# A change to a kernel

A Trainium2 kernel in raw Bass. Each change is traced through the code before it is run; then its result is given, and at the end why.

## The inputs

The reference program's inputs, by name, type and shape:

~~~text
x: float32 [8, 224, 512]
ctx_1024: float32 [8, 750, 512]
fside_1xSxS2_0: float32 [1, 224, 750]
mask_BxS2_bk0: bool [8, 750]
L0_xattn_in_proj_w: float32 [1536, 512]
L0_xattn_in_proj_b: float32 [1536]
L0_xattn_out_proj_w: float32 [512, 512]
L0_xattn_out_proj_b: float32 [512]
L0_ffn_prototypes: float32 [32, 512]
L0_ffn_B: float32 [32, 16, 512]
L0_ffn_A: float32 [32, 512, 16]
L0_ffn_bias: float32 [32, 512]
L0_ffn_temp: float32 []
~~~

## The kernel

This version passes the check below. Parts that the changes do not touch are left out, as marked.

~~~python
import itertools
import numpy as np
from contextlib import ExitStack
import concourse.bass as bass
from concourse import mybir
F32 = mybir.dt.float32
F32R = mybir.dt.float32r
U8 = mybir.dt.uint8
ALU = mybir.AluOpType
ACT = mybir.ActivationFunctionType
AX = mybir.AxisListType
P = 128
B, T, E = 8, 224, 512
S = 750
H, D = 16, 32
NP, RK = 32, 16
KT = E // P
HG = P // D
NG = H // HG
TC = 2
TW = T // TC
ST = 6
SW = S // ST
SH = (376, 374)
SO = (0, 376)
UG = HG * TC
UB = H * TC
SCALE = float(D) ** -0.5
EPS = 1e-5
FMAX = float(np.finfo(np.float32).max)
def apart(eng, passed):
    eng.sem_inc(passed, 1)
def layer_norm_stats(nc, eng, x, stats, mv, veps, sem, n, passed):
    apart(eng, passed)
    for c in range(TC):
        nc.vector.bn_stats(stats[:, c, :], x[:, c, :]).then_inc(sem, 1)
    eng.wait_ge(sem, n + 2)
    apart(eng, passed)
    for c in range(TC):
        nc.vector.bn_aggr(mv[:, c, :], stats[:, c, :]).then_inc(sem, 1)
    eng.wait_ge(sem, n + 4)
    return nc.vector.tensor_scalar(veps[:, :], mv[:, :, 1], EPS, None, ALU.add)
def rsqrt_refined(nc, eng, sd, veps, r, t, sem, n):
    nc.vector.reciprocal(r[:, :], sd[:, :]).then_inc(sem, 1)
    eng.wait_ge(sem, n + 1)
    nc.vector.tensor_tensor(t[:, 0, :], r[:, :], r[:, :], ALU.mult).then_inc(sem, 1)
    eng.wait_ge(sem, n + 2)
    nc.vector.tensor_tensor(t[:, 1, :], t[:, 0, :], veps[:, :], ALU.mult).then_inc(sem, 1)
    eng.wait_ge(sem, n + 3)
    nc.vector.tensor_scalar(t[:, 2, :], t[:, 1, :], -0.5, 1.5, ALU.mult, ALU.add).then_inc(sem, 1)
    eng.wait_ge(sem, n + 4)
    nc.vector.tensor_tensor(t[:, 3, :], t[:, 2, :], r[:, :], ALU.mult).then_inc(sem, 1)
    eng.wait_ge(sem, n + 5)
def cut(tensor, at, shape):
    flat = tensor[:, :, :].rearrange("p a b -> p (a b)")
    return flat[0:shape[0], at:at + shape[1] * shape[2]].rearrange("p (a b) -> p a b", a=shape[1])
HC = 376
HALF_AT = (0, S - HC)
K_AT = (0, 2)
UNITS = B * UB
BT = ST // 2
NSC = 3
NPB = 3
CHUNKS_AT = (20, 23, 26, 29, UB + 1, UB + 2, UB + 3, UB + 9, UB + 10, UB + 13, UB + 17, UB + 18)
EARLY = 3
OUT_AT = (8, 15, 22)
OUT_UNITS = tuple(tuple(u for u in range(first, first + 7) if u % UG != 1)[0:6] for first in OUT_AT)
SPLITS_AT = {5: 0, 11: 1, 19: 2, 26: 3}
BIASES_AT = {7: 0, 15: 1, 22: 2, 29: 3}
ATTENDED_AT = {2: 0, 9: 1, 17: 2, 24: 3}
MASKED = 2.0 ** 127
BIAS_MAX = 2.0 ** 126
KEYS, VALUES, QUERIES = "keys", "values", "queries"
KEY_TILES = [(KEYS, i) for i in range(2 * NG)]
VALUE_TILES = [(VALUES, s) for s in range(ST)]
QUERY_TILES = [(QUERIES, j) for j in range(NG // 2)]
FIRST_TILES = KEY_TILES + QUERY_TILES + VALUE_TILES
NEXT_TILES = [tile for half in range(2) for pair in itertools.zip_longest(
# ... lines 79 to 81 left out
NT = len(FIRST_TILES)
HALF_A_TILES = (2 * NG + NG // 2 + 3, 2 * NG)
STEPS = {KEYS: 3 * KT, VALUES: 3 * KT, QUERIES: 6 * KT}
WEIGHT = {KEYS: 171, VALUES: 231, QUERIES: 110}
X_AT = (4, 5)
def tiles_of(b):
    return FIRST_TILES if b == 0 else NEXT_TILES
def tile_ends(b):
    return list(itertools.accumulate(STEPS[kind] for kind, i in tiles_of(b)))
def tile_count(pos):
    b, n = divmod(pos, NT)
    kind = tiles_of(b)[n][0]
    a_batch = [k for k, i in FIRST_TILES].count(kind)
    return kind, b * a_batch + [k for k, i in tiles_of(b)[0:n + 1]].count(kind)
def step_shares(b):
    cost = [WEIGHT[kind] for kind, i in tiles_of(b) for m in range(STEPS[kind])]
    last = UB
# ... lines 99 to 111 left out
CUTS = [None] + [step_shares(b) for b in range(1, B)]
def key_staging(b, i):
    return (i % NG, i // NG) if b == 0 else (i % 2, 2 + NG * (b - 1) + i // 2)
def query_staging(b, j):
    return (1 - j, 0) if b == 0 else (0, 2 * b - 1 + j)
def ended(w, *pieces):
    b, u = w // UB + 1, w % UB
    if w < 0 or b >= B:
        return []
    cuts, ends = CUTS[b][u], tile_ends(b)
    return [(b, n) for n in range(NT) for p in pieces if cuts[p] < ends[n] <= cuts[p + 1]]
class Shared:
    def __init__(self, nc, ctx):
        def sb(name, shape, dt=F32):
            return ctx.enter_context(nc.sbuf_tensor(name, shape, dt))
# ... lines 127 to 134 left out
        self.v_first = sb("v_first", [P, ST, E])
        self.x1_first = cut(self.v_first, 0, [TW, EARLY * TC, E])
        self.at_hi = sb("at_hi", [P, KT, T], F32R)
        self.at_lo = sb("at_lo", [P, KT, T], F32R)
        self.bo_row = sb("bo_row", [TW, E])
        self.xb = sb("xb", [TW, TC, E])
        self.at_loaded = ctx.enter_context(nc.semaphore("at_loaded"))
        self.xr_loaded = ctx.enter_context(nc.semaphore("xr_loaded"))
        self.bo_loaded = ctx.enter_context(nc.semaphore("bo_loaded"))
        self.at_hi_ready = ctx.enter_context(nc.semaphore("at_hi_ready"))
        self.at_ready = ctx.enter_context(nc.semaphore("at_ready"))
        self.xb_ready = ctx.enter_context(nc.semaphore("xb_ready"))
        self.o_ready = ctx.enter_context(nc.semaphore("o_ready"))
        self.x1_ready = ctx.enter_context(nc.semaphore("x1_ready"))
        self.y2_ready = ctx.enter_context(nc.semaphore("y2_ready"))
        self.attn_stored = [ctx.enter_context(nc.semaphore(f"attn_stored{p}")) for p in range(2)]
def load_attended(eng, sh, x, attn_t, b, at_loaded, xr_loaded):
    eng.dma_start(sh.at_in, attn_t[b].rearrange("(g p) t -> p g t", p=P)).then_inc(at_loaded, 16)
    eng.dma_start(sh.x_res, x[b].rearrange("(c t) e -> t c e", c=TC)).then_inc(xr_loaded, 16)
def split_attended(eng, sh, part, at_loaded, loads, b, passed):
    hi, lo = part
    eng.wait_ge(at_loaded, 16 * loads)
    apart(eng, passed)
    eng.tensor_scalar(hi[:, :, :], sh.at_in, 1.0, 0.0, ALU.mult, ALU.add).then_inc(sh.at_hi_ready, 1)
    eng.wait_ge(sh.at_hi_ready, b + 1)
    eng.tensor_tensor(lo[:, :, :], sh.at_in, hi[:, :, :].bitcast(F32), ALU.subtract).then_inc(sh.at_ready, 1)
def add_output_bias(eng, sh, xr_loaded, loads):
    eng.wait_ge(xr_loaded, 16 * loads)
    for c in range(TC):
        last = eng.tensor_tensor(sh.xb[:, c, :], sh.x_res[:, c, :], sh.bo_row[:, :], ALU.add)
    last.then_inc(sh.xb_ready, 1)
def weave(nc, x, ctx_t, bias, mask, w_in_t, b_in, bv, b_out, scratch, attn_t, w_dram, sh):
    with ExitStack() as ctx:
        def sb(name, shape, dt=F32):
            return ctx.enter_context(nc.sbuf_tensor(name, shape, dt))
        def sem(name):
            return ctx.enter_context(nc.semaphore(name))
        def ps(name, shape):
            return ctx.enter_context(nc.psum_tensor(name, shape, F32))
# ... lines 174 to 176 left out
        NBLK = 3
        MROW = NBLK * D
# ... lines 179 to 283 left out
            def load_half(b, f):
                eng.dma_start(ctx_raw[:, :, :],
                              ctx_t[b, :, HALF_AT[f]:HALF_AT[f] + HC].rearrange("(k p) s -> p k s", p=P))\
                   .then_inc(ctx_loaded[f], 16)
            def load_x(b):
                eng.dma_start(x_in[:, :, :], x[b].rearrange("(c t) e -> t c e", c=TC)).then_inc(x_loaded, 16)
# ... lines 290 to 325 left out
            def store_attn(n):
                b, g = divmod(n, NG)
                eng.wait_ge(attn_ready, n + 1)
                eng.dma_start(attn_t[b, g * P:(g + 1) * P, :], attn[n % 2][:, :]).then_inc(attn_stored[n % 2], 16)
# ... lines 330 to 395 left out
        def _(eng):
# ... lines 397 to 400 left out
            def split(b, f, k):
                src = ctx_raw[:, k, :]
                eng.wait_ge(ctx_loaded[f], 16 * b)
                if k == 0:
                    eng.wait_ge(acc_ready, NT * (b - 1) + (HALF_A_TILES[b > 1] if f == 0 else NT))
                eng.tensor_scalar(ctx_hi[f][:, k, :], src, 1.0, 0.0, ALU.mult, ALU.add).then_inc(ctx_hi_done[f], 1)
                eng.wait_ge(ctx_hi_done[f], KT * b + k + 1)
                eng.tensor_tensor(ctx_lo[f][:, k, :], src, ctx_hi[f][:, k, :].bitcast(F32), ALU.subtract)\
                   .then_inc(ctx_ready[f], 1)
            def widen(n):
                eng.wait_ge(rsum_ready, n + 1)
                if n:
                    eng.wait_ge(out_ready, n)
                eng.tensor_copy(rsum_wide[:, :, :, :],
                                rsum[:, :].rearrange("t (c r) -> t c r", c=TC).unsqueeze(3)
                                .broadcast_to([TW, TC, HG, D])).then_inc(rsum_wide_ready, 1)
            def load_weights(i):
                j, k = divmod(i, KT)
                if i >= 2:
                    eng.wait_ge(wf_lo_done, i - 1)
                eng.dma_start(wf_stage[i % 2], w_dram[j][k * P:(k + 1) * P, :]).then_inc(wf_loaded[i % 2], 16)
            def split_weights(i):
                j, k = divmod(i, KT)
                eng.wait_ge(wf_loaded[i % 2], 16 * (i // 2 + 1))
                eng.tensor_scalar(w_hi[j][:, k, :], wf_stage[i % 2], 1.0, 0.0, ALU.mult, ALU.add)\
                   .then_inc(wf_hi_done, 1)
                eng.wait_ge(wf_hi_done, i + 1)
                eng.tensor_tensor(w_lo[j][:, k, :], wf_stage[i % 2], w_hi[j][:, k, :].bitcast(F32), ALU.subtract)\
                   .then_inc(wf_lo_done, 1)
            def root(b):
                eng.wait_ge(veps_ready, b + 1)
                eng.tensor_tensor(rstd[:, :], veps[:, :], halves[:, :], ALU.pow).then_inc(root_ready, 1)
# ... lines 433 to 502 left out
            def high_x(b, c, src):
                if b and c == 0:
                    eng.wait_ge(acc_ready, NT * (b - 1) + NT)
                eng.wait_ge(xt_ps_ready, TC * b + c + 1)
                nc.scalar.activation(xt_hi[:, :, c * TW:(c + 1) * TW],
                                     src[:, 0:KT * TW].rearrange("p (k t) -> p k t", k=KT),
                                     ACT.Copy).then_inc(xt_hi_ready, 1)
            def exp(w):
                eng.wait_ge(added, w + 1)
                nc.scalar.activation(scores[:, w % NSC, :], scores[:, w % NSC, :], ACT.Exp,
                                     bias=neg_max[:, w % UB:w % UB + 1], scale=-1.0,
                                     accum_out=sums[:, w % UB:w % UB + 1]).then_inc(exp_done, 1)
            def copy(w):
                q, h = divmod(w, HG)
                if h == 0 and q >= NPB:
                    eng.wait_ge(weigh_done, (q - NPB) // TC + 1)
                eng.wait_ge(prob_ready[1], w + 1)
                nc.scalar.activation(probs_sb[q % NPB][0:SW, h * ST + BT:(h + 1) * ST, :],
                                     prob_ps[1][0:SW, 0:BT * TW].rearrange("p (s t) -> p s t", s=BT),
                                     ACT.Copy).then_inc(prob_copied[1], 1)
            def sums_out(n):
                eng.wait_ge(out_ready, n + 1)
                nc.scalar.activation(rsum_t[:, :], out_ps[:, 256:256 + T], ACT.Copy).then_inc(rsum_t_ready, 1)
            def high_queries(k):
                eng.wait_ge(wq_loaded[k], 16)
                nc.scalar.activation(w_hi[0][:, k, :], w_stage[0][:, k, :], ACT.Copy, scale=-SCALE)\
                    .then_inc(wq_hi_ready, 1)
            def high_values(k):
                eng.wait_ge(wv_loaded[k], 16)
                nc.scalar.activation(w_hi[2][:, k, :], w_stage[2][:, k, :], ACT.Copy).then_inc(wv_hi_ready, 1)
# ... lines 533 to 579 left out
        def _(eng):
            def low_tile(b, n):
                kind, i = tiles_of(b)[n]
                src = acc[n % 2]
                if kind == KEYS:
# ... lines 585 to 587 left out
                    nc.vector.scalar_tensor_tensor(
                        k_lo[r][:, 0:SH[f]], src[:, 0:SH[f]], bias_col[:, NG + g:NG + g + 1],
                        k_hi[r][:, 0:SH[f]].bitcast(F32), ALU.add, ALU.subtract).then_inc(k_ready, 1)
                elif kind == VALUES:
                    if b >= 2:
# ... lines 593 to 600 left out
                else:
                    r, before = query_staging(b, i)
                    eng.wait_ge(q_hi_ready, NG * b + 2 * i + 2)
                    for m in range(2):
                        g = 2 * i + m
                        last = nc.vector.scalar_tensor_tensor(
                            q_lo[r][:, m, :], src[:, m * T:(m + 1) * T], nbq[:, g:g + 1],
                            q_hi[r][:, m, :].bitcast(F32), ALU.add, ALU.subtract)
                    last.then_inc(q_ready, 1)
            def low_x(b, c, src):
                eng.wait_ge(xt_hi_ready, TC * b + c + 1)
                nc.vector.tensor_tensor(xt_lo[:, :, c * TW:(c + 1) * TW],
                                        src[:, 0:KT * TW].rearrange("p (k t) -> p k t", k=KT),
                                        xt_hi[:, :, c * TW:(c + 1) * TW].bitcast(F32), ALU.subtract)\
                    .then_inc(xt_ready, 1)
            def x_stats(b, c):
                eng.wait_ge(x_loaded, 16 * (b + 1))
                nc.vector.bn_stats(stats[:, c, :], x_in[:, c, :]).then_inc(stat_step, 1)
            def x_variance(b):
                eng.wait_ge(stat_step, 2 * TC * b + TC)
                for c in range(TC):
                    nc.vector.bn_aggr(mv[:, c, :], stats[:, c, :]).then_inc(stat_step, 1)
                eng.wait_ge(stat_step, 2 * TC * (b + 1))
                nc.vector.tensor_scalar(veps[:, :], mv[:, :, 1], EPS, None, ALU.add).then_inc(veps_ready, 1)
            def residual(b, c):
                if c == 0:
                    eng.wait_ge(sh.xb_ready, b + 1)
                    eng.wait_ge(weigh_done, NG * (B - 1))
                eng.wait_ge(sh.o_ready, TC * b + c + 1)
                nc.vector.tensor_tensor(sh.x1_first[:, TC * b + c, :], acc[c][0:TW, :], sh.xb[:, c, :], ALU.add)\
                    .then_inc(sh.x1_ready, 1)
            def row_stats(c):
                eng.wait_ge(sh.x1_ready, c + 1)
                nc.vector.bn_stats(stats[:, c, :], sh.x1_first[:, c, :]).then_inc(stat_step, 1)
            def normalise_rows():
                eng.wait_ge(newton_step, 4 * B + 4)
                eng.wait_ge(wf_lo_done, len(w_dram) * KT)
                for c in range(TC):
                    last = nc.vector.tensor_scalar(sh.y2[:, c, :], sh.x1_first[:, c, :], mv[:, c, 0:1],
                                                   nwt[:, 3, c:c + 1], ALU.subtract, ALU.mult)
                last.then_inc(sh.y2_ready, 1)
            def newton(b):
                eng.wait_ge(root_ready, b + 1)
                nc.vector.tensor_tensor(nwt[:, 0, :], rstd[:, :], rstd[:, :], ALU.mult).then_inc(newton_step, 1)
                eng.wait_ge(newton_step, 4 * b + 1)
                nc.vector.tensor_tensor(nwt[:, 1, :], nwt[:, 0, :], veps[:, :], ALU.mult).then_inc(newton_step, 1)
                eng.wait_ge(newton_step, 4 * b + 2)
                nc.vector.tensor_scalar(nwt[:, 2, :], nwt[:, 1, :], -0.5, 1.5, ALU.mult, ALU.add)\
                    .then_inc(newton_step, 1)
                eng.wait_ge(newton_step, 4 * b + 3)
                nc.vector.tensor_tensor(nwt[:, 3, :], nwt[:, 2, :], rstd[:, :], ALU.mult).then_inc(newton_step, 1)
            def normalise(b, c):
                eng.wait_ge(newton_step, 4 * b + 4)
                nc.vector.tensor_scalar(x_in[:, c, :], x_in[:, c, :], mv[:, c, 0:1], nwt[:, 3, c:c + 1],
                                        ALU.subtract, ALU.mult).then_inc(xn_ready, 1)
            def low_queries(k):
                eng.wait_ge(wq_hi_ready, k + 1)
                nc.vector.scalar_tensor_tensor(w_lo[0][:, k, :], w_stage[0][:, k, :], -SCALE,
                                               w_hi[0][:, k, :].bitcast(F32), ALU.mult, ALU.subtract)\
                    .then_inc(wq_ready, 1)
            def low_values(k):
                eng.wait_ge(wv_hi_ready, k + 1)
                nc.vector.tensor_tensor(w_lo[2][:, k, :], w_stage[2][:, k, :], w_hi[2][:, k, :].bitcast(F32),
                                        ALU.subtract).then_inc(wv_ready, 1)
            def negate_bias(c):
                eng.wait_ge(bias_loaded, 16)
                nc.vector.tensor_scalar(neg_bias[:, c, :], neg_bias[:, c, :], -1.0, BIAS_MAX, ALU.mult, ALU.min)\
                    .then_inc(bias_ready, 1)
            def add(w):
                if w >= NSC:
                    eng.wait_ge(prob_ready[1], w - NSC + 1)
                eng.wait_ge(score_ready, w + 1)
                at = 786 * (w % 2)
                nc.vector.tensor_tensor_reduce(
                    out=scores[:, w % NSC, :], in0=score_ps[:, at:at + S], in1=neg_bias[:, w // HG % TC, :],
                    scale=1.0, scalar=FMAX, op0=ALU.add, op1=ALU.min,
                    accum_out=neg_max[:, w % UB:w % UB + 1]).then_inc(added, 1)
            def copy(w):
                q, h = divmod(w, HG)
                if h == 0 and q >= NPB:
                    eng.wait_ge(weigh_done, (q - NPB) // TC + 1)
                eng.wait_ge(prob_ready[0], w + 1)
                nc.vector.tensor_copy(probs_sb[q % NPB][0:SW, h * ST:h * ST + BT, :],
                                      prob_ps[0][0:SW, 0:BT * TW].rearrange("p (s t) -> p s t", s=BT))\
                    .then_inc(prob_copied[0], 1)
            def invert(n):
                eng.wait_ge(exp_done, UG * (n + 1))
                if n:
                    eng.wait_ge(rsum_wide_ready, n)
                g = n % NG
                nc.vector.reciprocal(rsum[:, :], sums[:, g * UG:(g + 1) * UG]).then_inc(rsum_ready, 1)
            def output(n):
                eng.wait_ge(rsum_t_ready, n + 1)
                eng.wait_ge(attn_stored[n % 2], 1 + 16 * (n // 2))
                nc.vector.tensor_tensor(attn[n % 2][:, :], out_ps[:, 0:T], rsum_t[:, :], ALU.mult)\
                    .then_inc(attn_ready, 1)
# ... lines 697 to 699 left out
            for k in range(KT):
                eng.wait_ge(wk_hi_ready, k + 1)
                nc.vector.tensor_tensor(w_lo[1][:, k, :], w_stage[1][:, k, :], w_hi[1][:, k, :].bitcast(F32),
                                        ALU.subtract).then_inc(wk_ready, 1)
                eng.wait_ge(ctx_hi_done[0], k + 1)
                nc.vector.tensor_tensor(ctx_lo[0][:, k, :], ctx_raw[:, k, :], ctx_hi[0][:, k, :].bitcast(F32),
                                        ALU.subtract).then_inc(ctx_ready[0], 1)
            eng.wait_ge(bias_col_loaded, 16)
            nc.vector.tensor_scalar(nbq[:, :], bias_col[:, 0:NG], -SCALE, None, ALU.mult).then_inc(nbq_ready, 1)
            eng.wait_ge(nbq_ready, 1)
            for n in range(NT):
# ... lines 711 to 722 left out
                if n < 2:
                    for k in range(2 * n, 2 * n + 2):
                        eng.wait_ge(ctx_hi_done[1], k + 1)
                        nc.vector.tensor_tensor(ctx_lo[1][:, k, :], ctx_raw_b[:, k, :],
                                                ctx_hi[1][:, k, :].bitcast(F32), ALU.subtract)\
                            .then_inc(ctx_ready[1], 1)
                if n in (2, 2 * NG + 4):
# ... lines 730 to 789 left out
        def _(eng):
# ... lines 791 to 793 left out
            PASSES = ((0, 0), (0, 1), (1, 0))
            def project_steps(b, m0, m1):
                first = 0
                for n, (kind, i) in enumerate(tiles_of(b)):
# ... lines 798 to 832 left out
                    first = end
            def project_out(n, m0, m1):
                for m in range(m0, m1):
                    c, r = divmod(m, 3 * NG)
                    k, (a, d) = r // 3, PASSES[r % 3]
                    if m == 0:
                        eng.wait_ge(sh.at_ready, n + 1)
                    if r == 0:
                        if n == 0:
                            kind, count = tile_count(NT * B - TC + c)
                            eng.wait_ge(evacuated[kind], count)
                        else:
                            eng.wait_ge(sh.x1_ready, TC * (n - 1) + c + 1)
                    last = nc.tensor.matmul(acc[c][0:TW, :], at_part[n % 2][a][:, k, c * TW:(c + 1) * TW],
                                            w_part[d][0][:, k, :], start=(r == 0), stop=(r == 3 * NG - 1))
                    if r == 3 * NG - 1:
                        last.then_inc(sh.o_ready, 1)
            def turn_x(b, c, dst):
                eng.wait_ge(xn_ready, TC * b + c + 1)
                for k in range(KT):
                    last = nc.tensor.transpose(dst[:, k * TW:(k + 1) * TW], x_in[:, c, k * P:(k + 1) * P],
                                               ident[0:TW, 0:TW])
                last.then_inc(xt_ps_ready, 1)
# ... lines 856 to 872 left out
            def turn(w, j):
                if j == 0:
                    eng.wait_ge(exp_done, w + 1)
                if w:
                    eng.wait_ge(prob_copied[j], w)
                for s in range(BT):
                    last = nc.tensor.transpose(prob_ps[j][0:SW, s * TW:(s + 1) * TW],
                                               scores[:, w % NSC, (BT * j + s) * SW:(BT * j + s + 1) * SW],
                                               ident[0:TW, 0:TW])
                last.then_inc(prob_ready[j], 1)
# ... lines 883 to 896 left out
            def turn_sums(n):
                eng.wait_ge(rsum_wide_ready, n + 1)
                for c in range(TC):
                    last = nc.tensor.transpose(out_ps[:, 256 + c * TW:256 + (c + 1) * TW],
                                               rsum_wide[:, c, :, :].rearrange("t r d -> t (r d)"),
                                               ident[0:TW, 0:TW])
                last.then_inc(out_ready, 1)
# ... lines 904 to 915 left out
            for w in range(UNITS + 2):
# ... lines 917 to 932 left out
                for n, step in out:
                    project_out(n, step, step + 2)
                if w < UNITS:
                    turn(w, 1)
                project_steps(b + 1, m[2], m[3])
                for n, step in out:
                    project_out(n, step + 2, step + 4)
                if u % UG == 1 and w > UG:
                    weigh(w // UG - 1)
                    turn_sums(w // UG - 1)
def finish(nc, x, attn_t, protos, protos_t, f_bias, temp, out, sh):
    with ExitStack() as ctx:
        def sb(name, shape, dt=F32):
            return ctx.enter_context(nc.sbuf_tensor(name, shape, dt))
        def sem(name):
            return ctx.enter_context(nc.semaphore(name))
        def ps(name, shape):
            return ctx.enter_context(nc.psum_tensor(name, shape, F32))
        PM = P // RK
        MT = NP // PM
# ... lines 953 to 958 left out
        p2 = sb("p2", [NP, 1])
        bst_raw = sb("bst_raw", [P, E])
        bst_hi = sb("bst_hi", [P, E], F32R)
        bst = sb("bst", [P, E], F32R)
        temp_col = sb("temp_col", [TW, 1])
        t_neg = sb("t_neg", [TW, 1])
# ... lines 965 to 968 left out
        at_ready, xb_ready = sh.at_ready, sh.xb_ready
        x1 = sb("x1", [TW, B - EARLY, TC, E])
        y2 = sh.y2
        yt_hi = sb("yt_hi", [P, KT, T], F32R)
# ... lines 973 to 990 left out
        wt = sb("wt", [TW, 2, TC])
        pick = sb("pick", [TW, 2, TC, NP])
        route = sb("route", [TW, TC, NP])
        route_st = sb("route_st", [TW, TC, 4, NP], F32R)
        route_wide = sb("route_wide", [TW, TC, NP, RK])
        route_t = sb("route_t", [P, T], F32R)
        h_sb = sb("h_sb", [P, MT, T])
        gated = sb("gated", [P, MT, T])
        g_hi = sb("g_hi", [P, MT, T], F32R)
        g_lo = sb("g_lo", [P, MT, T], F32R)
        y_out = [sb(f"y_out{c}", [TW, E]) for c in range(TC)]
        big = [ps(f"big{c}", [P, 512]) for c in range(TC)]
        tr = [ps(f"tr{c}", [P, 512]) for c in range(TC)]
        dot_ps = ps("dot_ps", [P, 512])
        route_ps = ps("route_ps", [P, 512])
        h_ps = [ps(f"h_ps{j}", [P, 512]) for j in range(2)]
        pt_loaded = sem("pt_loaded")
        protos_loaded = sem("protos_loaded")
        small_loaded = sem("small_loaded")
        bst_ready = sem("bst_ready")
        small_step = sem("small_step")
        small_ready = sem("small_ready")
        pt_ready = sem("pt_ready")
        p2_ready = sem("p2_ready")
        passed = sem("passed3")
        at_more_loaded = sem("at_more_loaded")
        xr_more_loaded = sem("xr_more_loaded")
        iota_ready = sem("iota_ready")
        o_ready, x1_ready, y2_ready = sh.o_ready, sh.x1_ready, sh.y2_ready
        ln_step = sem("ln_step3")
        veps_ready = sem("veps_ready3")
        sd_ready = sem("sd_ready3")
        x2_ready = sem("x2_ready")
        yt_ps_ready = sem("yt_ps_ready")
        yt_hi_ready = sem("yt_hi_ready")
        yt_ready = sem("yt_ready")
        dot_ps_ready = sem("dot_ps_ready")
        dot_ready = sem("dot_ready")
        dot_t_ready = sem("dot_t_ready")
        d2_ready = sem("d2_ready")
        dist_ready = sem("dist_ready")
# ... lines 1032 to 1051 left out
        TOPS = 10
        LAST = B - 1
        block = ctx.enter_context(nc.Block())
        @block.sync
        def _(eng):
            for started in (*y_stored,):
                eng.sem_inc(started, 1)
            def store(b):
                for c in range(TC):
                    eng.wait_ge(y_ready, 1 + TC * b + c + 1)
                    eng.dma_start(out[b, c * TW:(c + 1) * TW, :], y_out[c][:, :]).then_inc(y_stored[c], 16)
            eng.dma_start(pt_stage[:, :, :], protos_t.rearrange("(k p) n -> p k n", p=P)).then_inc(pt_loaded, 16)
            eng.dma_start(protos_sb[:, :], protos).then_inc(protos_loaded, 16)
            for r in range(4):
                eng.dma_start(bst_raw[r * NP:(r + 1) * NP, :], f_bias).then_inc(small_loaded, 16)
            eng.dma_start(temp_col[:, :], temp.partition_broadcast(TW)).then_inc(small_loaded, 16)
            for b in range(B):
                store(b)
# ... lines 1070 to 1072 left out
        def _(eng):
            eng.iota(iota[:, :], [[1, NP]], 0, 0, allow_small_or_imprecise_dtypes=True).then_inc(iota_ready, 1)
            def load(b):
                eng.wait_ge(at_ready, b)
                eng.wait_ge(xb_ready, b)
                load_attended(eng, sh, x, attn_t, b, at_more_loaded, xr_more_loaded)
            def split(b):
                eng.wait_ge(o_ready, TC * b)
                eng.wait_ge(y2_ready, b - EARLY)
                split_attended(eng, sh, (at_hi, at_lo), at_more_loaded, b - EARLY, b, passed)
                eng.wait_ge(x1_ready, TC * b)
                add_output_bias(eng, sh, xr_more_loaded, b - EARLY)
            for p in range(2):
                eng.wait_ge(sh.attn_stored[p], 1 + 16 * B * NG // 2)
            for b in range(EARLY + 1, B):
                load(b)
                split(b)
        @block.scalar
        def _(eng):
            for started in (wide_ready, g_hi_ready, x2_ready):
                eng.sem_inc(started, 1)
            def deviation(b):
                eng.wait_ge(veps_ready, b)
                nc.scalar.activation(sd[:, :], veps[:, :], ACT.Sqrt).then_inc(sd_ready, 1)
            def norm(b):
                eng.wait_ge(y2_ready, b + 1)
                for c in range(TC):
                    eng.wait_ge(yt_ps_ready, TC * b + c + 1)
                    nc.scalar.activation(yt_hi[:, :, c * TW:(c + 1) * TW],
                                         tr[c][:, 0:KT * TW].rearrange("p (k t) -> p k t", k=KT),
                                         ACT.Copy).then_inc(yt_hi_ready, 1)
                for c in range(TC):
                    eng.wait_ge(x2_ready, 1 + TC * b + c)
                    nc.scalar.activation(squares[:, :], y2[:, c, :], ACT.Square,
                                         accum_out=x2[:, c:c + 1]).then_inc(x2_ready, 1)
            def copy_h(b, j):
                eng.wait_ge(h_ps_ready, 2 * b + j + 1)
                nc.scalar.activation(h_sb[:, 2 * j:2 * j + 2, :],
                                     h_ps[j][:, 0:2 * T].rearrange("p (m t) -> p m t", m=2),
                                     ACT.Copy).then_inc(h_ready, 1)
            def distance_root(b):
                eng.wait_ge(d2_ready, b + 1)
                nc.scalar.activation(dist[:, :, :], d2[:, :, :], ACT.Sqrt).then_inc(dist_ready, 1)
            def second_weight(b):
                eng.wait_ge(gap_ready, b + 1)
                nc.scalar.activation(ez[:, :], gap[:, :], ACT.Exp, scale=inv_t[:, 0:1]).then_inc(ez_ready, 1)
            def widen_route(b):
                eng.wait_ge(route_ready, b + 1)
                nc.scalar.activation(route_wide[:, :, :, :],
                                     route[:, :, :].unsqueeze(3).broadcast_to([TW, TC, NP, RK]),
                                     ACT.Copy).then_inc(wide_ready, 1)
            def route_turned(b):
                eng.wait_ge(route_ps_ready, 1 + b + 1)
                nc.scalar.activation(route_t[:, :], route_ps[:, 0:T], ACT.Copy).then_inc(route_t_ready, 1)
            def experts(b):
                eng.wait_ge(gated_ready, b + 1)
                nc.scalar.activation(g_hi[:, :, :], gated[:, :, :], ACT.Copy).then_inc(g_hi_ready, 1)
            norm(0)
            eng.wait_ge(pt_loaded, 16)
            nc.scalar.activation(pt_hi[:, :, :], pt_stage[:, :, :], ACT.Copy).then_inc(small_step, 1)
            eng.wait_ge(protos_loaded, 16)
            nc.scalar.activation(proto_squares[:, :], protos_sb[:, :], ACT.Square, accum_out=p2[:, :])\
                .then_inc(p2_ready, 1)
            eng.wait_ge(p2_ready, 1)
            deviation(1)
            eng.wait_ge(small_loaded, 16 * 5)
            nc.scalar.activation(bst_hi[:, :], bst_raw[:, :], ACT.Copy).then_inc(bst_ready, 1)
            distance_root(0)
            eng.wait_ge(small_ready, 1)
            second_weight(0)
            copy_h(0, 0)
            copy_h(0, 1)
            widen_route(0)
            norm(1)
            for b in range(LAST):
                projecting = b + EARLY + 2 < B
                route_turned(b)
                experts(b)
                if b + 2 < B:
                    deviation(b + 2)
                if not projecting:
                    copy_h(b + 1, 0)
                distance_root(b + 1)
                second_weight(b + 1)
                if projecting:
                    copy_h(b + 1, 0)
                copy_h(b + 1, 1)
                widen_route(b + 1)
                if b + 2 < B:
                    norm(b + 2)
            eng.wait_ge(y_ps_ready, TC * (LAST - 1) + 1)
            for c in range(TC):
                eng.wait_ge(tail_gated, c + 1)
                if c == 1:
                    eng.wait_ge(y_ps_ready, TC * LAST)
                nc.scalar.activation(g_hi[:, :, c * TW:(c + 1) * TW], gated[:, :, c * TW:(c + 1) * TW], ACT.Copy)\
                    .then_inc(tail_g_hi, 1)
            route_turned(LAST)
        @block.vector
        def _(eng):
            for started in (y_ready,):
                eng.sem_inc(started, 1)
            def small_first():
                eng.wait_ge(small_step, 1)
                nc.vector.tensor_tensor(pt_lo[:, :, :], pt_stage[:, :, :], pt_hi[:, :, :].bitcast(F32), ALU.subtract)\
                    .then_inc(pt_ready, 1)
            def small_later():
                eng.wait_ge(bst_ready, 1)
                for r in range(4):
                    rows = slice(r * NP, (r + 1) * NP)
                    if r % 2 == 0:
                        nc.vector.tensor_copy(bst[rows, :], bst_hi[rows, :].bitcast(F32))
                    else:
                        nc.vector.tensor_tensor(bst[rows, :], bst_raw[rows, :], bst_hi[rows, :].bitcast(F32),
                                                ALU.subtract)
                nc.vector.tensor_scalar(t_neg[:, :], temp_col[:, :], -1.0, 0.1, ALU.mult, ALU.max)\
                    .then_inc(small_step, 1)
                eng.wait_ge(small_step, 2)
                nc.vector.tensor_tensor(t_abs[:, :], temp_col[:, :], t_neg[:, :], ALU.max).then_inc(small_step, 1)
                eng.wait_ge(small_step, 3)
                nc.vector.reciprocal(inv_t[:, :], t_abs[:, :]).then_inc(small_ready, 1)
                eng.wait_ge(iota_ready, 1)
            def residual(b, c):
                if c == 0:
                    eng.wait_ge(xb_ready, b + 1)
                eng.wait_ge(o_ready, TC * b + c + 1)
                nc.vector.tensor_tensor(x1_of(b)[:, c, :], big[c][0:TW, :], xb[:, c, :], ALU.add)\
                    .then_inc(x1_ready, 1)
            def x1_of(b):
                return sh.x1_first[:, TC * b:TC * (b + 1), :] if b < EARLY else x1[:, b - EARLY, :, :]
            def norm(b):
                eng.wait_ge(x1_ready, TC * (b + 1))
                layer_norm_stats(nc, eng, x1_of(b), stats, mv, veps, ln_step, 9 * (b - 1), passed)\
                    .then_inc(veps_ready, 1)
            def normalise(b):
                eng.wait_ge(sd_ready, b)
                rsqrt_refined(nc, eng, sd, veps, rstd, nwt, ln_step, 9 * (b - 1) + 4)
                eng.wait_ge(x2_ready, 1 + TC * b)
                for c in range(TC):
                    last = nc.vector.tensor_scalar(y2[:, c, :], x1_of(b)[:, c, :], mv[:, c, 0:1],
                                                   nwt[:, 3, c:c + 1], ALU.subtract, ALU.mult)
                last.then_inc(y2_ready, 1)
            def yt_low(b):
                for c in range(TC):
                    eng.wait_ge(yt_hi_ready, TC * b + c + 1)
                    nc.vector.tensor_tensor(yt_lo[:, :, c * TW:(c + 1) * TW],
                                            tr[c][:, 0:KT * TW].rearrange("p (k t) -> p k t", k=KT),
                                            yt_hi[:, :, c * TW:(c + 1) * TW].bitcast(F32), ALU.subtract)\
                        .then_inc(yt_ready, 1)
            def routing_dot(b):
                eng.wait_ge(dot_ps_ready, b + 1)
                nc.vector.tensor_scalar(dot[:, :], dot_ps[0:NP, 0:T], -2.0, p2[:, 0:1], ALU.mult, ALU.add)\
                    .then_inc(dot_ready, 1)
            def routing(b):
                n = TOPS * b
                eng.wait_ge(dot_t_ready, b + 1)
                eng.wait_ge(x2_ready, 1 + TC * (b + 1))
                for c in range(TC):
                    last = nc.vector.tensor_scalar(d2[:, c, :], dot_ps[0:TW, 256 + c * NP:256 + (c + 1) * NP],
                                                   x2[:, c:c + 1], 0.0, ALU.add, ALU.max)
                last.then_inc(d2_ready, 1)
                eng.wait_ge(dist_ready, b + 1)
                nc.vector.tensor_scalar(near[:, :, :], dist[:, :, :], -1.0, None, ALU.mult).then_inc(top_step, 1)
                eng.wait_ge(top_step, n + 1)
                apart(eng, passed)
                for c in range(TC):
                    nc.vector.max(top[:, c, :], near[:, c, :]).then_inc(top_step, 1)
                eng.wait_ge(top_step, n + 3)
                nc.vector.tensor_tensor(gap[:, :], top[:, :, 1], top[:, :, 0], ALU.subtract).then_inc(gap_ready, 1)
                for c in range(TC):
                    nc.vector.max_index(top_at[:, c, :], top[:, c, :], near[:, c, :]).then_inc(top_step, 1)
                eng.wait_ge(top_step, n + 5)
                nc.vector.tensor_copy(top_f[:, :, :], top_at[:, :, 0:2]).then_inc(top_step, 1)
            def routing_weights(b):
                n = TOPS * b
                eng.wait_ge(ez_ready, b + 1)
                nc.vector.tensor_scalar(ez1[:, :], ez[:, :], 1.0, None, ALU.add).then_inc(top_step, 1)
                eng.wait_ge(top_step, n + 7)
                nc.vector.reciprocal(wt[:, 0, :], ez1[:, :]).then_inc(top_step, 1)
                eng.wait_ge(top_step, n + 8)
                nc.vector.tensor_tensor(wt[:, 1, :], wt[:, 0, :], ez[:, :], ALU.mult).then_inc(top_step, 1)
                eng.wait_ge(top_step, n + 9)
                for j in range(2):
                    for c in range(TC):
                        last = nc.vector.tensor_scalar(pick[:, j, c, :], iota[:, :], top_f[:, c, j:j + 1],
                                                       wt[:, j, c:c + 1], ALU.is_equal, ALU.mult)
                last.then_inc(top_step, 1)
                eng.wait_ge(top_step, n + 10)
                eng.wait_ge(wide_ready, 1 + b)
                nc.vector.tensor_tensor(route[:, :, :], pick[:, 0, :, :], pick[:, 1, :, :], ALU.add)\
                    .then_inc(route_ready, 1)
                eng.wait_ge(route_ready, b + 1)
                eng.wait_ge(route_ps_ready, 1 + b)
                two = [TW, TC, 2, NP]
                nc.vector.tensor_copy(route_st[:, :, 0:2, :], route[:, :, :].unsqueeze(2).broadcast_to(two))\
                    .then_inc(route_st_ready, 1)
                eng.wait_ge(route_st_ready, 2 * b + 1)
                nc.vector.tensor_tensor(route_st[:, :, 2:4, :], route[:, :, :].unsqueeze(2).broadcast_to(two),
                                        route_st[:, :, 0:2, :].bitcast(F32), ALU.subtract)\
                    .then_inc(route_st_ready, 1)
            def gate(b):
                eng.wait_ge(h_ready, 2 * b + 2)
                eng.wait_ge(g_hi_ready, 1 + b)
                for c in range(TC):
                    eng.wait_ge(wide_ps_ready, TC * b + c + 1)
                    last = nc.vector.tensor_tensor(gated[:, :, c * TW:(c + 1) * TW],
                                                   big[c][:, 0:MT * TW].rearrange("p (m t) -> p m t", m=MT),
                                                   h_sb[:, :, c * TW:(c + 1) * TW], ALU.mult)
                last.then_inc(gated_ready, 1)
            def gated_low(b):
                eng.wait_ge(g_hi_ready, 1 + b + 1)
                nc.vector.tensor_tensor(g_lo[:, :, :], gated[:, :, :], g_hi[:, :, :].bitcast(F32), ALU.subtract)\
                    .then_inc(g_ready, 1)
            def result(b, c):
                eng.wait_ge(y_ps_ready, TC * b + c + 1)
                eng.wait_ge(y_stored[c], 1 + 16 * b)
                nc.vector.tensor_tensor(y_out[c][:, :], h_ps[c][0:TW, :], x1_of(b)[:, c, :], ALU.add)\
                    .then_inc(y_ready, 1)
            def tail_gate(c):
                eng.wait_ge(h_ready, 2 * LAST + 2)
                eng.wait_ge(wide_ps_ready, TC * LAST + c + 1)
                nc.vector.tensor_tensor(gated[:, :, c * TW:(c + 1) * TW],
                                        big[c][:, 0:MT * TW].rearrange("p (m t) -> p m t", m=MT),
                                        h_sb[:, :, c * TW:(c + 1) * TW], ALU.mult).then_inc(tail_gated, 1)
            def tail_low(c):
                eng.wait_ge(tail_g_hi, c + 1)
                nc.vector.tensor_tensor(g_lo[:, :, c * TW:(c + 1) * TW], gated[:, :, c * TW:(c + 1) * TW],
                                        g_hi[:, :, c * TW:(c + 1) * TW].bitcast(F32), ALU.subtract)\
                    .then_inc(tail_g, 1)
            yt_low(0)
            small_first()
            norm(1)
            residual(EARLY, 0)
            residual(EARLY, 1)
            eng.wait_ge(p2_ready, 1)
            routing_dot(0)
            normalise(1)
            small_later()
            routing(0)
            residual(EARLY + 1, 0)
            residual(EARLY + 1, 1)
            routing_weights(0)
            yt_low(1)
            for b in range(LAST):
                ahead = b + EARLY + 2
                if b:
                    result(b - 1, 1)
                gate(b)
                routing_dot(b + 1)
                if b + 2 < B:
                    norm(b + 2)
                gated_low(b)
                if ahead < B:
                    residual(ahead, 0)
                routing(b + 1)
                if ahead < B:
                    residual(ahead, 1)
                if b + 2 < B:
                    normalise(b + 2)
                routing_weights(b + 1)
                result(b, 0)
                if b + 2 < B:
                    yt_low(b + 2)
            tail_gate(0)
            tail_gate(1)
# ... lines 1338 to 1343 left out
        def _(eng):
            for started in (route_ps_ready,):
                eng.sem_inc(started, 1)
            def three_passes(out_ap, left, right, tiles, first=True, last=True):
                n = 0
                for k in range(tiles):
                    for a, c in ((0, 0), (0, 1), (1, 0)):
                        ins = nc.tensor.matmul(out_ap, left(a, k), right(c, k), start=(first and n == 0),
                                               stop=(last and n == 3 * tiles - 1))
                        n += 1
                return ins
            def w_of(j):
                return lambda a, k: (w_hi, w_lo)[a][j][:, k, :]
            def project_out(b, c):
                if c == 0:
                    eng.wait_ge(at_ready, b + 1)
                if b > EARLY:
                    eng.wait_ge(x1_ready, TC * (b - 1) + c + 1)
                if b > EARLY + 1:
                    eng.wait_ge(gated_ready, b - EARLY - 1)
                three_passes(big[c][0:TW, :], lambda a, k: (at_hi, at_lo)[a][:, k, c * TW:(c + 1) * TW], w_of(0), NG)\
                    .then_inc(o_ready, 1)
            def transpose_y(b):
                eng.wait_ge(y2_ready, b + 1)
                for c in range(TC):
                    for k in range(KT):
                        last = nc.tensor.transpose(tr[c][:, k * TW:(k + 1) * TW], y2[:, c, k * P:(k + 1) * P],
                                                   ident[0:TW, 0:TW])
                    last.then_inc(yt_ps_ready, 1)
            def distances(b):
                eng.wait_ge(yt_ready, TC * (b + 1))
                three_passes(dot_ps[0:NP, 0:T], lambda a, k: (pt_hi, pt_lo)[a][:, k, :],
                             lambda c, k: (yt_hi, yt_lo)[c][:, k, :], KT).then_inc(dot_ps_ready, 1)
            def down(b, j, m):
                if m == 0:
                    if b >= 2:
                        eng.wait_ge(y_ready, 1 + TC * (b - 2) + j + 1)
                    if b == 1:
                        eng.wait_ge(h_ready, j + 1)
                tile = 2 * j + m
                last = three_passes(h_ps[j][:, m * T:(m + 1) * T],
                                    lambda a, k: (w_hi, w_lo)[a][1][:, k, tile * P:(tile + 1) * P],
                                    lambda c, k: (yt_hi, yt_lo)[c][:, k, :], KT)
                if m == 1:
                    last.then_inc(h_ps_ready, 1)
            def transpose_dot(b):
                eng.wait_ge(dot_ready, b + 1)
                apart(eng, passed)
                for c in range(TC):
                    last = nc.tensor.transpose(dot_ps[0:TW, 256 + c * NP:256 + (c + 1) * NP],
                                               dot[:, c * TW:(c + 1) * TW], ident[0:NP, 0:NP])
                last.then_inc(dot_t_ready, 1)
            def transpose_routes(b):
                eng.wait_ge(wide_ready, 1 + b + 1)
                for c in range(TC):
                    if b < LAST:
                        eng.wait_ge(x1_ready, TC * min(b + EARLY + 1, LAST) + c + 1)
                    else:
                        eng.wait_ge(gated_ready, LAST)
                    for m in range(MT):
                        last = nc.tensor.transpose(
                            big[c][:, m * TW:(m + 1) * TW],
                            route_wide[:, c, m * PM:(m + 1) * PM, :].rearrange("t n r -> t (n r)"),
                            ident[0:TW, 0:TW])
                    last.then_inc(wide_ps_ready, 1)
                eng.wait_ge(route_st_ready, 2 * b + 2)
                for c in range(TC):
                    last = nc.tensor.transpose(route_ps[:, c * TW:(c + 1) * TW],
                                               route_st[:, c, :, :].rearrange("t r n -> t (r n)").bitcast(F32),
                                               ident[0:TW, 0:TW])
                last.then_inc(route_ps_ready, 1)
            def up(b, c, m0=0, m1=MT):
                if m0 == 0:
                    if b < LAST:
                        eng.wait_ge(h_ready, 2 * (b + 1) + c + 1)
                        eng.wait_ge(g_ready, b + 1)
                    else:
                        eng.wait_ge(y_ready, 1 + TC * (LAST - 1) + c + 1)
                        eng.wait_ge(tail_g, c + 1)
                three_passes(h_ps[c][0:TW, :],
                             lambda a, k: (g_hi, g_lo)[a][:, m0 + k, c * TW:(c + 1) * TW],
                             lambda a, k: (w_hi, w_lo)[a][2][:, m0 + k, :], m1 - m0, first=(m0 == 0), last=False)
                if m1 == MT:
                    eng.wait_ge(route_t_ready, b + 1)
                    nc.tensor.matmul(h_ps[c][0:TW, :], route_t[:, c * TW:(c + 1) * TW], bst[:, :],
                                     start=False, stop=True).then_inc(y_ps_ready, 1)
            transpose_y(0)
            for c in range(TC):
                project_out(EARLY, c)
            eng.wait_ge(pt_ready, 1)
            distances(0)
            down(0, 0, 0)
            transpose_dot(0)
            for c in range(TC):
                project_out(EARLY + 1, c)
            down(0, 0, 1)
            down(0, 1, 0)
            down(0, 1, 1)
            transpose_y(1)
            eng.wait_ge(small_ready, 1)
            for b in range(LAST):
                ahead = b + EARLY + 2
                transpose_routes(b)
                distances(b + 1)
                if ahead < B:
                    project_out(ahead, 0)
                    transpose_dot(b + 1)
                    project_out(ahead, 1)
                    down(b + 1, 0, 0)
                else:
                    down(b + 1, 0, 0)
                    transpose_dot(b + 1)
                down(b + 1, 0, 1)
                down(b + 1, 1, 0)
                down(b + 1, 1, 1)
                up(b, 0)
                if b + 2 < B:
                    transpose_y(b + 2)
                    up(b, 1)
                else:
                    up(b, 1, 0, 2)
                    transpose_routes(LAST)
                    up(b, 1, 2, MT)
            for c in range(TC):
                up(LAST, c)
def build(nc, x, ctx_t, bias, mask, w_in_t, b_in, bv, w_out_t, b_out, protos, protos_t, fb_t, fa_t, f_bias, temp,
          out):
    scratch = {
        "q": nc.dram_tensor("q_parts", [B, 2, E, T], F32, kind="Internal").ap(),
        "k": nc.dram_tensor("k_parts", [B, 2, E, S], F32, kind="Internal").ap(),
        "v": nc.dram_tensor("v_all", [B, NG, SW, ST, P], F32, kind="Internal").ap(),
        "mask": nc.dram_tensor("mask_rows", [B, S], F32, kind="Internal").ap(),
    }
    attn_t = nc.dram_tensor("attn_t", [B, E, T], F32, kind="Internal").ap()
# ... lines 1478 to 1481 left out
def kernel(**inputs):
# ... lines 1483 to 1505 left out
    for name, a in laid.items():
        a = np.ascontiguousarray(a)
        arrays[f"in_{name}"] = a
        args.append(nc.dram_tensor(f"in_{name}", a.shape, mybir.dt.from_np(a.dtype), kind="ExternalInput").ap())
    out = nc.dram_tensor("out", (B, T, E), F32, kind="ExternalOutput").ap()
# ... lines 1511 to 1514 left out
~~~

## The check

Each version is built for the chip and then run in the instruction-level simulator with its race detector on. The run must end, and the outputs must be finite and agree with the reference within bounds. A version can fail by a data race, a semaphore race, a deadlock, NaN or inf, wrong values, a read of memory that it has not written, or a refusal by the build. The simulator fills memory that was never written with NaN and refuses most reads of bytes that still belong to an earlier tile. The race detector takes semaphore waits and drains, with what follows from them, as order. Queue order serves between TensorE's matmuls and transposes, except in the row-tile case below; on another engine it does not order a compute instruction's write after an earlier compute instruction's read, whatever the distance. It also counts as data races, when nothing orders them, two engines on one PSUM bank and 32-partition quadrant, reads included; two matmuls from different row tiles of one tiling mode into one bank and quadrant; and two Pool instructions in which different Q7 cores both read or both write the same 16 partitions, the cores being counted from each operand's start partition. A wait on an engine's compute instruction covers its earlier compute instructions. Most reads of SBUF or PSUM bytes last written under another tensor's name are refused, padding included.

## Change 1, to the kernel above

~~~diff
--- before.py
+++ after.py
@@ -1008,6 +1008,7 @@
         protos_loaded = sem("protos_loaded")
         small_loaded = sem("small_loaded")
         bst_ready = sem("bst_ready")
+        bst_parts_ready = sem("bst_parts_ready")
         small_step = sem("small_step")
         small_ready = sem("small_ready")
         pt_ready = sem("pt_ready")
@@ -1094,13 +1095,14 @@
             def deviation(b):
                 eng.wait_ge(veps_ready, b)
                 nc.scalar.activation(sd[:, :], veps[:, :], ACT.Sqrt).then_inc(sd_ready, 1)
-            def norm(b):
+            def yt_high(b):
                 eng.wait_ge(y2_ready, b + 1)
                 for c in range(TC):
                     eng.wait_ge(yt_ps_ready, TC * b + c + 1)
                     nc.scalar.activation(yt_hi[:, :, c * TW:(c + 1) * TW],
                                          tr[c][:, 0:KT * TW].rearrange("p (k t) -> p k t", k=KT),
                                          ACT.Copy).then_inc(yt_hi_ready, 1)
+            def row_squares(b):
                 for c in range(TC):
                     eng.wait_ge(x2_ready, 1 + TC * b + c)
                     nc.scalar.activation(squares[:, :], y2[:, c, :], ACT.Square,
@@ -1127,7 +1129,8 @@
             def experts(b):
                 eng.wait_ge(gated_ready, b + 1)
                 nc.scalar.activation(g_hi[:, :, :], gated[:, :, :], ACT.Copy).then_inc(g_hi_ready, 1)
-            norm(0)
+            yt_high(0)
+            row_squares(0)
             eng.wait_ge(pt_loaded, 16)
             nc.scalar.activation(pt_hi[:, :, :], pt_stage[:, :, :], ACT.Copy).then_inc(small_step, 1)
             eng.wait_ge(protos_loaded, 16)
@@ -1138,12 +1141,13 @@
             eng.wait_ge(small_loaded, 16 * 5)
             nc.scalar.activation(bst_hi[:, :], bst_raw[:, :], ACT.Copy).then_inc(bst_ready, 1)
             distance_root(0)
+            yt_high(1)
             eng.wait_ge(small_ready, 1)
             second_weight(0)
+            row_squares(1)
             copy_h(0, 0)
+            widen_route(0)
             copy_h(0, 1)
-            widen_route(0)
-            norm(1)
             for b in range(LAST):
                 projecting = b + EARLY + 2 < B
                 route_turned(b)
@@ -1159,7 +1163,8 @@
                 copy_h(b + 1, 1)
                 widen_route(b + 1)
                 if b + 2 < B:
-                    norm(b + 2)
+                    yt_high(b + 2)
+                    row_squares(b + 2)
             eng.wait_ge(y_ps_ready, TC * (LAST - 1) + 1)
             for c in range(TC):
                 eng.wait_ge(tail_gated, c + 1)
@@ -1176,15 +1181,18 @@
                 eng.wait_ge(small_step, 1)
                 nc.vector.tensor_tensor(pt_lo[:, :, :], pt_stage[:, :, :], pt_hi[:, :, :].bitcast(F32), ALU.subtract)\
                     .then_inc(pt_ready, 1)
-            def small_later():
+            def bias_parts():
                 eng.wait_ge(bst_ready, 1)
                 for r in range(4):
                     rows = slice(r * NP, (r + 1) * NP)
                     if r % 2 == 0:
-                        nc.vector.tensor_copy(bst[rows, :], bst_hi[rows, :].bitcast(F32))
+                        last = nc.vector.tensor_copy(bst[rows, :], bst_hi[rows, :].bitcast(F32))
                     else:
-                        nc.vector.tensor_tensor(bst[rows, :], bst_raw[rows, :], bst_hi[rows, :].bitcast(F32),
-                                                ALU.subtract)
+                        last = nc.vector.tensor_tensor(bst[rows, :], bst_raw[rows, :], bst_hi[rows, :].bitcast(F32),
+                                                       ALU.subtract)
+                last.then_inc(bst_parts_ready, 1)
+            def temperature():
+                eng.wait_ge(small_loaded, 16 * 5)
                 nc.vector.tensor_scalar(t_neg[:, :], temp_col[:, :], -1.0, 0.1, ALU.mult, ALU.max)\
                     .then_inc(small_step, 1)
                 eng.wait_ge(small_step, 2)
@@ -1307,12 +1315,13 @@
             eng.wait_ge(p2_ready, 1)
             routing_dot(0)
             normalise(1)
-            small_later()
+            temperature()
             routing(0)
+            yt_low(1)
             residual(EARLY + 1, 0)
+            routing_weights(0)
             residual(EARLY + 1, 1)
-            routing_weights(0)
-            yt_low(1)
+            bias_parts()
             for b in range(LAST):
                 ahead = b + EARLY + 2
                 if b:
@@ -1434,17 +1443,19 @@
             distances(0)
             down(0, 0, 0)
             transpose_dot(0)
+            transpose_y(1)
             for c in range(TC):
                 project_out(EARLY + 1, c)
             down(0, 0, 1)
             down(0, 1, 0)
             down(0, 1, 1)
-            transpose_y(1)
-            eng.wait_ge(small_ready, 1)
+            distances(1)
+            eng.wait_ge(bst_parts_ready, 1)
             for b in range(LAST):
                 ahead = b + EARLY + 2
                 transpose_routes(b)
-                distances(b + 1)
+                if b:
+                    distances(b + 1)
                 if ahead < B:
                     project_out(ahead, 0)
                     transpose_dot(b + 1)
~~~

### Trace

**Step 1. The diff in order.**
- New semaphore `bst_parts_ready`.
- ACT: `norm` is split into `yt_high` (reads `tr`, writes `yt_hi`, increments `yt_hi_ready`) and `row_squares` (reads `y2`, writes `x2`).
- ACT prologue: `yt_high(0)`, `row_squares(0)`; `yt_high(1)` now follows `distance_root(0)`; `row_squares(1)` follows `second_weight(0)`; `widen_route(0)` comes before `copy_h(0, 1)`.
- ACT loop: the same pair for b+2.
- DVE: `small_later` becomes `bias_parts` (`bst`) and `temperature` (`t_neg`, `t_abs`, `inv_t`), the latter with a `small_loaded` wait.
- DVE prologue: `yt_low(1)` (reads `tr`, writes `yt_lo`) directly after `routing(0)`; `routing_weights(0)` between the two residuals; `bias_parts` last.
- PE: `transpose_y(1)` moves ahead of `project_out(EARLY + 1, c)` and three `down(0, ...)` calls; `distances(1)` moves ahead of the loop; the PE wait is on `bst_parts_ready`.

**Step 2. Semaphore `bst_parts_ready`.** Its sole increment follows the r=3 write. A wait on that DVE instruction covers the r=0..2 writes. PE waits for 1 before the loop, and the first read of `bst` is in `up(0, 0)`. That reader is closed. ACT's `bst_hi` and the DMA's `bst_raw` reach DVE through `bst_ready`, incremented after ACT waited on `small_loaded` 80.

**Step 3. Temperature.** Four `bst_raw` loads and one `temp_col` load give 5 × 16 = 80, and `eng.wait_ge(small_loaded, 16 * 5)` demands all of it. `small_step` goes to 1 from ACT (`pt_hi`), 2 from `t_neg`, 3 from `t_abs`. `small_first` waited for 1 earlier on DVE, so the numbering is intact. `inv_t` is read by `second_weight(0)` after ACT's own wait on `small_ready`. PE's dropped `small_ready` wait served `bst` only, replaced in step 2.

**Step 4. `tr` under the early `transpose_y(1)`.** It waits `y2_ready` ≥ 2. The second increment comes from `normalise(1)` on DVE, after `yt_low(0)`, the last DVE read of `tr`. `yt_low(0)` itself waited for `yt_hi_ready` 1 and 2, so ACT's `yt_high(0)` reads are finished too. The write of `tr[0]` and `tr[1]` is ordered after both readers.

**Step 5. `y2` and `x2`.** `normalise(1)` waits `x2_ready` ≥ 1 + 2 = 3, which is the start value plus both `row_squares(0)` steps. Batch 1's `row_squares` waits for 3 and 4 and reads the `y2` guarded by `yt_high(1)`'s wait for `y2_ready` 2. Does it overwrite `x2` while `routing(0)` reads it? `distance_root(0)` on ACT waited for `d2_ready` 1, which follows those reads. No overlap there.

**Step 6. `dot_ps` under the early `distances(1)`.** It writes `dot_ps[0:32, 0:224]`, while `routing(0)` reads columns 256 to 319 of the same bank, including quadrant 0. The Trainium skill's page "PSUM — Partial Sum Buffer" makes two engines on one bank and quadrant a collision, so an order is required. `distances(1)` waits `yt_ready` ≥ 4, incremented by `yt_low(1)` at c=1, which stands after `routing(0)` and `routing_dot(0)` on DVE. That wait covers both readers. `start` on the new group clears nothing still being accumulated, since the transposes are complete.

**Step 7. Can the new order lock?** ACT reaches `yt_high(1)` after `dist` for batch 0; DVE's `routing(0)` needs `dot_t_ready` 1, `x2_ready` 3 and `dist_ready` 1. PE has issued `transpose_dot(0)` before it blocks on `y2_ready` 2. DVE's `normalise(1)` needs `sd_ready` 1 (`deviation(1)`) and `x2_ready` 3, neither behind that block. Next, `yt_low(1)` gets `yt_hi_ready` 3 and 4. `residual(4, 0)` needs `o_ready` 9, from a PE projection waiting for `at_ready` 5 and `x1_ready` 7, both reachable after batch 3. `widen_route(0)` needs `route_ready` 1, and `routing_weights(0)` needs `ez_ready` 1 and the starting `wide_ready` 1. PE's `distances(1)` and `bst_parts_ready` waits are met in turn. No cycle appears.

**Step 8. Who still reads `yt_hi` when `yt_high(1)` writes it?** There is one buffer: `yt_hi = sb("yt_hi", [P, KT, T], F32R)`. The PE readers for batch 0 are `distances(0)` and the four `down(0, j, m)`, through `lambda c, k: (yt_hi, yt_lo)[c][:, k, :]`. PE's order is now:

distances(0), down(0,0,0), transpose_dot(0), transpose_y(1), project_out(4,0), project_out(4,1), down(0,0,1), down(0,1,0), down(0,1,1), distances(1).

Before the change, `norm(1)` came after `copy_h(0, 1)`, which waits `h_ps_ready` ≥ 2, and `transpose_y(1)` came after `down(0, 1, 1)`. Either ordered all the reads before the write.

Now `yt_high(1)` waits `y2_ready` 2, `yt_ps_ready` 3 and 4, with earlier ACT waits up to `d2_ready` 1. The latest PE instruction those cover is the c=1 part of `transpose_y(1)`. That covers `down(0,0,0)`, but not the three later calls. `copy_h(0, 0)` and `copy_h(0, 1)`, where ACT waits for `h_ps_ready`, both stand after `yt_high(1)`.

**Step 9. Is there an order through another path?** The reverse direction would also do: the three `down` calls wait for nothing at b=0, since the `if b >= 2` and `if b == 1` waits are skipped. `project_out(4, c)` before them waits for `at_ready` 5 and `x1_ready` 7 and 8, all of which derive from batch 3 work and the Pool split, not from `yt_hi_ready`. Thus the ACT write of `yt_hi[:, :, 0:112]` and PE's reads in `down(0,0,1)` are unordered both ways.

**Step 10. `yt_lo` likewise.** `yt_low(1)` on DVE waits `yt_hi_ready` 3 and 4 and writes `yt_lo`, while `down(0,0,1)`, `down(0,1,0)` and `down(0,1,1)` still have to read batch 0's values. DVE has no wait on `h_ps_ready` or `h_ready` before it. This is a second race with the same origin. If the writes land first, three of the four hidden tiles of batch 0 are computed from batch 1's rows.

**Step 11. Later trips.** In the loop, `yt_high(b + 2)` follows `copy_h(b + 1, 1)`, waiting `h_ps_ready` 2(b+1)+2: 4 at b=0, 14 at b=5. `transpose_y(b + 2)` follows `down(b+1, 1, 1)`. The steady state keeps its guard; only the prologue loses it. `if b:` skips only the already issued `distances(1)`, so `dot_ps_ready` counts stay right.

**Step 12. Weighing.** Build limits and deadlock show nothing. The missing order on `yt_hi` and `yt_lo` holds for every schedule, and wrong values would only follow from it. The forecast is a data race between ACT's `yt_high(1)` (then DVE's `yt_low(1)`) and PE's remaining `down(0, ...)` reads.

Verdict before the run: it fails with a data race (chance of passing: 3 in 100).

### Result

The version failed with a data race.

~~~text
RaceCondition: Single-core race (core 0)
READ(yt_hi) without proper synchronization with prior op WRITE(yt_hi) which is Activation instruction #686, but this READ is only synchronized with Activation instructions through #683.
Prior Instruction I-12241 : ACT Activation wait:S[yt_ps_ready]>=3 out=[dt.float32r@yt_hi_set:[[896, 128], [224, 4], [1, 112]]] in=[dt.float32@tr0_set:[[512, 128], [1, 448]], 0, 1, 0] func=ActivationFunctionType.Copy  update:S[yt_hi_ready]++1
Current Instruction I-13185 :  PE Matmult out=[dt.float32@h_ps0_set+224:[[512, 128], [1, 224]]] in=[dt.float32r@yt_hi_set:[[896, 128], [1, 224]], dt.float32r@w_hi1_set+128:[[2048, 128], [1, 128]]] start_tensor_calc=True stop_tensor_calc=False tile_size=(128, 128) tile_position=(0, 0) 
~~~

## Why change 1 failed

Another version passed the same check. Against the failing version:

~~~diff
--- before.py
+++ after.py
@@ -1141,13 +1141,13 @@
             eng.wait_ge(small_loaded, 16 * 5)
             nc.scalar.activation(bst_hi[:, :], bst_raw[:, :], ACT.Copy).then_inc(bst_ready, 1)
             distance_root(0)
-            yt_high(1)
+            copy_h(0, 0)
             eng.wait_ge(small_ready, 1)
             second_weight(0)
+            yt_high(1)
+            copy_h(0, 1)
+            widen_route(0)
             row_squares(1)
-            copy_h(0, 0)
-            widen_route(0)
-            copy_h(0, 1)
             for b in range(LAST):
                 projecting = b + EARLY + 2 < B
                 route_turned(b)
@@ -1317,9 +1317,9 @@
             normalise(1)
             temperature()
             routing(0)
+            routing_weights(0)
             yt_low(1)
             residual(EARLY + 1, 0)
-            routing_weights(0)
             residual(EARLY + 1, 1)
             bias_parts()
             for b in range(LAST):
@@ -1443,12 +1443,12 @@
             distances(0)
             down(0, 0, 0)
             transpose_dot(0)
+            down(0, 0, 1)
+            down(0, 1, 0)
+            down(0, 1, 1)
             transpose_y(1)
             for c in range(TC):
                 project_out(EARLY + 1, c)
-            down(0, 0, 1)
-            down(0, 1, 0)
-            down(0, 1, 1)
             distances(1)
             eng.wait_ge(bst_parts_ready, 1)
             for b in range(LAST):
~~~

The early transposes free ACT too soon. On PE, `transpose_y(1)` now stands before `project_out(EARLY + 1, c)` and `down(0, 0, 1)`, `down(0, 1, 0)`, `down(0, 1, 1)`. ACT's `yt_high(1)` starts its first half once `yt_ps_ready` is 3, which covers only `down(0, 0, 0)`, and overwrites the single `yt_hi`. I-12241 is that write. I-13185, with output at `h_ps0` +224 and weights at +128, is the first matmul of `down(0, 0, 1)`, which should read batch 0. At b=0 `down` has no wait, so PE knows ACT only through #683 and the write is #686.

In the kernel before change 1 the same reads were safe: `transpose_y(1)` followed `down(0, 1, 1)`, and `norm(1)` followed `copy_h(0, 1)`. Hunk 3 puts the three `down` calls before `transpose_y(1)` again, so `yt_ps_ready` 3 implies that all batch 0 reads are done. That is a cure.

The rule comes from the code and the message. The architecture page agrees that engines run in parallel and that unsynchronised access to one memory is a hazard. A chip could be harmed: two projections of 12 matmuls each stand between transposes and reads, which may give ACT time to write batch 1's rows. That is inferred from the code; no chip run is shown.

The trace in hindsight. Steps 8 and 9 decided it: they name the buffer, the ACT write that needs only `yt_ps_ready` 3, and `down(0,0,1)` with no wait, exactly the pair in the message. One clause of step 9 is too broad: `x1_ready` 7 and 8 come from DVE after `yt_low(0)`, so they do follow `yt_hi_ready` 1 and 2; they do not follow 3, the increment of the racing write, so its conclusion stands. Recounted: `o_ready` 9, `x1_ready` 7 and 8, `x2_ready` 3, `yt_ready` 4, and `h_ps_ready` 4 at b=0 and 14 at b=5 all hold.

Step 10's second race, on `yt_lo`, follows from the code but the message does not report it. The passing version does not have it: `yt_low(1)` waits for `yt_hi_ready` 3, which now follows the three `down` calls. That version also keeps `distances(1)` before the loop and the `bst_parts_ready` wait, in line with steps 2 and 6. No deciding step rested on left-out lines.

To carry over. When a producer such as a transpose is moved earlier on its queue, list the later readers of the single buffer that its consumer overwrites (here `yt_hi`, then `yt_lo`), and check that the consumer's semaphore wait still covers the last of them.
